# A change to a kernel

A Trainium2 kernel in raw Bass. Each change is traced through the code before it is run; then its result is given, and at the end why.

## The inputs

The reference program's inputs, by name, type and shape:

~~~text
L0_attn_x: float32 [4, 1024, 256]
L0_attn_w_attn: float32 [768, 256]
L0_attn_w_proj: float32 [256, 256]
L0_ffn_gate_w: float32 [8, 256]
L0_ffn_gate_b: float32 [8]
L0_ffn_expert_bias: float32 [8]
L0_ffn_w1: float32 [8, 256, 1024]
L0_ffn_b1: float32 [8, 1024]
L0_ffn_w2: float32 [8, 1024, 256]
L0_ffn_b2: float32 [8, 256]
~~~

## The kernel

This version passes the check below. Parts that the changes do not touch are left out, as marked.

~~~python
from contextlib import ExitStack
import concourse.bass as bass
from concourse import mybir
F32 = mybir.dt.float32
F16 = mybir.dt.float16
BF16 = mybir.dt.bfloat16
I32 = mybir.dt.int32
ALU = mybir.AluOpType
ACT = mybir.ActivationFunctionType
X_AX = mybir.AxisListType.X
B, T, D = 4, 1024, 256
NT = B * T
NC = NT // 128
CPB = T // 128
H = 16
E = 8
# ... lines 17 to 23 stand in the diff
        self.sem, self.count, self.items, self.seen = sem, 0, [], {}
    def wait(self, *tokens):
        for t in tokens:
# ... lines 27 to 29 left out
            if self.seen.get(id(sem), 0) < v:
                self.seen[id(sem)] = v
                self.items.append(lambda e, sem=sem, v=v: e.wait_ge(sem, v))
    def do(self, fn, *tokens, sig=True):
        self.wait(*tokens)
        if sig:
            self.count += 1
            self.items.append(lambda e: fn(e).then_inc(self.sem, 1))
            return (self.sem, self.count)
        self.items.append(fn)
        return None
    def dma(self, fn, slot, *tokens):
        self.wait(*tokens)
        slot.count += 16
        self.items.append(lambda e: fn(e).then_inc(slot.sem, 16))
        return (slot.sem, slot.count)
# ... lines 46 to 51 left out
def program(nc, x, wall, wp, gb, eb, w1, b1, w2, b2, cst, cst2, tri, out):
    ctx = ExitStack()
    with ctx:
        def sb(name, shape, dt):
            return ctx.enter_context(nc.sbuf_tensor(name, shape, dt))
        def sem(name):
            return ctx.enter_context(nc.semaphore(name))
        def slot(name):
            return Slot(sem(name))
        PS = [ctx.enter_context(nc.psum_tensor(f"ps{i}", [128, 512], F32)) for i in range(8)]
# ... lines 62 to 81 stand in the diff
        mv = sb("mv", [128, 2], F32)
# ... lines 83 to 88 stand in the diff
        B1 = sb("B1", [128, E, 8], F32)
        B1S = sb("B1S", [128, E * 8], F32)
        MX = sb("MX", [128, E, 2], F32)
        MXA = sb("MXA", [128, E, 2], F32)
        BM = sb("BM", [128, E], F32)
        BMA = sb("BMA", [128, E], F32)
        ea = sb("ea", [128, E, 2], I32)
        eb1 = sb("eb1", [128, E], I32)
# ... lines 97 to 106 stand in the diff
        pe, ve, ac, po, sp = (Engine(sem(n)) for n in ("s_pe", "s_ve", "s_ac", "s_po", "s_sp"))
# ... lines 108 to 146 stand in the diff
            a = ve.do(lambda e: e.tensor_scalar(nvi[:, 0:1], nv[:, 0:1].bitcast(I32), 1, None,
                                                ALU.logical_shift_right), a)
            a = ve.do(lambda e: e.tensor_scalar(rs[:, :].bitcast(I32), nvi[:, 0:1], -1.0, float(0x5f3759df),
                                                ALU.mult, ALU.add), a)
            for _ in range(3):
                a = po.do(lambda e: e.tensor_scalar(nv[:, 1:2], rs[:, :], rs[:, 0:1], nv[:, 0:1],
                                                    ALU.mult, ALU.mult), a)
# ... lines 154 to 311 stand in the diff
                b = ve.do(lambda e: e.scalar_tensor_tensor(
                    Eh[:, ex:ex + 1], ea[:, ex, 0:1], 9.0, eb1[:, ex:ex + 1], ALU.add, ALU.max), a, t_eb1)
                ve.do(lambda e: e.tensor_scalar(ti[:, ex, 0:2], ea[:, ex, :], -1.0, 268.0, ALU.mult, ALU.add))
# ... lines 315 to 321 left out
                ve.do(lambda e: e.tensor_scalar(SC[:, ex, 0:3], ti[:, ex, 0:3], 23, None,
                                                ALU.logical_shift_left), a)
                a = ve.do(lambda e: e.tensor_scalar(TAs[:, ex, :], TAi[:, ex, :], 23, None,
# ... lines 325 to 389 stand in the diff
        TT = VA[:, 768:1024].rearrange("p (e c) -> p e c", e=E)
        PI = VA[:, 1024:1280].rearrange("p (e c) -> p e c", e=E)
        M1 = VA[:, 1280:1312]
# ... lines 393 to 396 left out
        PLI = VA[:, 1440:1472].bitcast(I32)
        NSI = VA[:, 1472:1480].bitcast(I32)
        NSF = VA[:, 1480:1488]
# ... lines 400 to 411 stand in the diff
            return ap.rearrange("p (c o) -> p c o", o=1).broadcast_to((128, ap.shape[1], n))
# ... lines 413 to 420 stand in the diff
        a = ve.do(lambda e: e.tensor_tensor(R2, R2, wt, ALU.mult), a)
        a = ve.do(lambda e: e.tensor_reduce(M2, R2, X_AX, ALU.max), a)
        a = ve.do(lambda e: e.tensor_tensor(O32, bc(M2, E), wt, ALU.is_equal), a)
# ... lines 424 to 426 left out
        a = ve.do(lambda e: e.tensor_copy(TT, PS[0][:, 256:512].rearrange("p (c e) -> p e c", e=E)), b)
        a = ve.do(lambda e: e.tensor_tensor_scan(VA[:, 1024:1280], LC[:, D_RST:D_RST + 256], VA[:, 768:1024], 0.0,
                                                 ALU.mult, ALU.add), a, t_lc)
# ... lines 430 to 436 stand in the diff
        b = ve.do(lambda e: e.tensor_reduce(ESF, GE[:, :, 0:7], X_AX, ALU.add), b)
        t_es = ve.do(lambda e: e.tensor_copy(es[:, :], ESF), b)
        a = ve.do(lambda e: e.tensor_tensor(PI, PI, TT, ALU.subtract))
# ... lines 440 to 445 left out
        ve.do(lambda e: e.tensor_scalar(SLI, POSI, 7, None, ALU.logical_shift_right), a)
        a = ve.do(lambda e: e.tensor_scalar(PLI, POSI, 127, None, ALU.bitwise_and), a)
        a = ve.do(lambda e: e.tensor_copy(M1, SLI), a)
# ... lines 449 to 456 stand in the diff
                                              start=(c == 0), stop=(c == NC - 1)), a, sig=(c == NC - 1))
        a = ve.do(lambda e: e.tensor_scalar(IDF, PS[1][:, NS:2 * NS], 128.0, 4096.0, ALU.mult, ALU.add), b)
# ... lines 459 to 479 stand in the diff
        t_w = tw["w", E - 1]
        reg = {}
        scr_done = tuple(g("st", c) for c in range(NC - 3, NC))
        def gather(s):
            tk["g", s] = po.dma(lambda e: e.indirect_dma_start(
                XG[s % NG], None, scr, bass.IndirectOffsetOnAxis(ids[:, s:s + 1], 0),
# ... lines 486 to 492 stand in the diff
                x16[:, 256:512], xg[:, 0:256], float(2 ** XSH), x16[:, 0:256], ALU.mult, ALU.subtract), a)
            def addb(e):
                r = e.value_load(es[0:1, s:s + 1], min_val=0, max_val=E - 1)
                reg["ve"] = r
                return e.tensor_tensor(RB[s % 3], xg[:, 256:512], B2[:, bass.ds(r * 256, 256)], ALU.add)
            tk["rb", s] = ve.do(addb, t_b2, t_es, g("g", s), g("o", s - 3))
        def pe_tx(s):
# ... lines 500 to 506 stand in the diff
        def pe_g1(s):
            xt = XT16[s % 2]
            def first(e):
# ... lines 510 to 513 left out
            ac.wait(t_es)
# ... lines 515 to 517 left out
            for f in range(8):
                bank = PS[2 * (s % 2) + f // 4]
                dst = bank[:, (f % 4) * 128:(f % 4 + 1) * 128]
                n = 0
                for k in range(2):
                    for wl, xl in ((0, 0), (0, 1), (1, 0)):
                        n += 1
                        off = wl * 2048 + k * 1024 + f * 128
                        a = pe.do(lambda e, off=off, xl=xl, k=k, n=n, dst=dst: e.matmul(
# ... lines 527 to 529 left out
                            sig=(n == 6 and f % 4 == 3))
                if f % 4 == 3:
                    for ff in range(f - 3, f + 1):
                        src = bank[:, (ff % 4) * 128:(ff % 4 + 1) * 128]
                        tk["hr", (s, ff)] = ac.do(lambda e, ff=ff, src=src: e.activation(
                            H32[s % 2][:, ff * 128:(ff + 1) * 128], src, ACT.Relu,
                            bias=B1S[:, bass.ds(reg["ac", s] * 8 + ff, 1)],
                            scale=TAs[:, :, 0][:, bass.ds(reg["ac", s], 1)].bitcast(F32)),
# ... lines 538 to 585 left out
        po.wait(*(g("sc", s) for s in range(NS - 3, NS)))
# ... lines 587 to 592 left out
def kernel(**inputs):
# ... lines 594 to 599 left out
    wall = np.concatenate([inputs["L0_attn_w_attn"], inputs[p + "gate_w"]], 0)
    wall = np.ascontiguousarray(wall.T.reshape(2, 128, 776).transpose(1, 0, 2))
    wp = np.ascontiguousarray(np.asarray(inputs["L0_attn_w_proj"]).T.reshape(2, 128, 256).transpose(1, 0, 2))
    gb = np.ascontiguousarray(np.broadcast_to(np.asarray(inputs[p + "gate_b"])[None], (128, E)))
    eb = np.ascontiguousarray(np.broadcast_to(np.asarray(inputs[p + "expert_bias"])[None], (128, E)))
    w1 = np.ascontiguousarray(np.asarray(inputs[p + "w1"]).reshape(E, 2, 128, F).transpose(0, 2, 1, 3)
                              .reshape(E, 128, 2048))
    w2 = np.ascontiguousarray(np.asarray(inputs[p + "w2"]).reshape(E, 8, 128, D).transpose(0, 2, 1, 3)
                              .reshape(E, 128, 2048))
    b1 = np.ascontiguousarray(np.asarray(inputs[p + "b1"]).reshape(E, 8, 128).transpose(2, 0, 1))
    b2 = np.ascontiguousarray(np.broadcast_to(np.asarray(inputs[p + "b2"]).reshape(1, E * D), (128, E * D)))
    i = np.arange(128)
# ... lines 612 to 620 stand in the diff
    cst2[:, D_P:D_P + 128] = i[None]
    cst2[:, D_C32:D_C32 + 32] = np.arange(32)[None] - 32
    cst2[:, D_RST:D_RST + 256] = (np.arange(256) % 32 != 0)[None]
    tri = (i[:, None] < i[None, :]).astype(np.float32)
# ... lines 625 to 635 left out
~~~

## The check

Each version is built for the chip and then run in the instruction-level simulator with its race detector on. The run must end, and the outputs must be finite and agree with the reference within bounds. A version can fail by a data race, a semaphore race, a deadlock, NaN or inf, wrong values, a read of memory that it has not written, or a refusal by the build. The simulator fills memory that was never written with NaN and refuses most reads of bytes that still belong to an earlier tile. The race detector takes semaphore waits and drains, with what follows from them, as order. Queue order serves between TensorE's matmuls and transposes, except in the row-tile case below; on another engine it does not order a compute instruction's write after an earlier compute instruction's read, whatever the distance. It also counts as data races, when nothing orders them, two engines on one PSUM bank and 32-partition quadrant, reads included; two matmuls from different row tiles of one tiling mode into one bank and quadrant; and two Pool instructions in which different Q7 cores both read or both write the same 16 partitions, the cores being counted from each operand's start partition. A wait on an engine's compute instruction covers its earlier compute instructions. Most reads of SBUF or PSUM bytes last written under another tensor's name are refused, padding included.

## Change 1, to the kernel above

~~~diff
--- before.py
+++ after.py
@@ -17,7 +17,7 @@
 F = 1024
 NS = NT // 128 + E - 1
 XSH = 10
-C_ID, C_MASK, C_BD, C_HM, C_WT, C_SL, C_T, C_N = (0, 128, 256, 384, 392, 400, 439, 440)
+C_ID, C_MASK, C_PM, C_ONE, C_WT, C_SL, C_T, C_N = (0, 128, 256, 290, 298, 306, 345, 346)
 D_RST, D_P, D_C32, D_N = (0, 256, 384, 416)
 class Engine:
     def __init__(self, sem):
@@ -62,20 +62,13 @@
         W = sb("W", [128, E * 8192], F16)
         ST = sb("ST", [128, 4096], F32)
         CT = sb("CT", [128, C_N], F32)
-        XR = [sb(f"XR{i}", [128, 512], F32) for i in range(3)]
-        xT = sb("xT", [128, 2, 128], F32)
-        WA = sb("WA", [128, 2, 776], F32)
-        WP = sb("WP", [128, 2, 256], F32)
-        QK = sb("QK", [128, 512], F32)
-        VB = [sb(f"VB{i}", [128, 16 * 128], F32) for i in range(2)]
-        qkT = sb("qkT", [128, 4, 128], F32)
-        QM = sb("QM", [128, 16, 128], F32)
-        SM = sb("SM", [128, 16, 128], F32)
-        CU = sb("CU", [128, 2, 128], F32)
-        PR = sb("PR", [128, 2, 128], F32)
-        RC = sb("RC", [128, 256], F32)
-        yT = sb("yT", [128, 2, 128], F32)
-        SS = sb("SS", [128, 2, 128], F32)
+        XR = [sb(f"XR{i}", [128, 512], F32) for i in range(4)]
+        xT = [sb(f"xT{i}", [128, 512], F16) for i in range(2)]
+        WA = sb("WA", [128, 2, 2, 776], F16)
+        WP = sb("WP", [128, 2, 2, 256], F16)
+        AR = sb("AR", [128, 7968], F32)
+        T32 = sb("T32", [128, 272], F32)
+        T16 = sb("T16", [128, 3, 272], BF16)
         L = sb("L", [128, NC, E], F32)
         GBE = sb("GBE", [128, 2, E], F32)
         st6 = sb("st6", [128, 6], F32)
@@ -83,6 +76,7 @@
         rs = sb("rs", [128, 1], F32)
         nv = sb("nv", [128, 4], F32)
         nvi = sb("nvi", [128, 1], I32)
+        DN = sb("DN", [128, 16], F32)
         tri16 = sb("tri16", [128, 128], BF16)
         one16 = sb("one16", [128, 128], BF16)
         id16 = sb("id16", [128, 128], F16)
@@ -97,10 +91,30 @@
         Eh = sb("Eh", [128, E], I32)
         ti = sb("ti", [128, E, 4], I32)
         SC = sb("SC", [128, E, 4], I32)
-        TA = sb("TA", [128, E], F32)
-        TG = sb("TG", [128, E], F32)
+        TAi = sb("TAi", [128, E, 2], I32)
+        TAs = sb("TAs", [128, E, 2], I32)
+        ni = sb("ni", [128, 4], I32)
+        nw = sb("nw", [128, 2], F32)
+        SI = sb("SI", [128, 8], I32)
+        SV = sb("SV", [128, 8], I32)
+        EP = sb("EP", [128, 1], F32)
         es = sb("es", [128, NS], I32)
         ids = sb("ids", [128, NS], I32)
+        def ar(a, n, dt=F32):
+            v = AR[:, a:a + n]
+            return v if dt == F32 else v.bitcast(dt)
+        KZ = ar(0, 1024, F16).rearrange("p (j i n) -> p j i n", j=8, i=2)
+        QS = ar(1024, 512, F16).rearrange("p (j n) -> p j n", j=8)
+        SH = ar(1536, 1024, F16).rearrange("p (h n) -> p h n", h=16)
+        SL = ar(2560, 1024, F16).rearrange("p (h n) -> p h n", h=16)
+        S32 = [ar(3584 + 512 * i, 512) for i in range(2)]
+        QK = ar(4608, 512)
+        P16 = ar(6944, 1024, F16)
+        V16 = [ar(5632 + 272 * i, 272, F16).rearrange("p (l h e) -> p l h e", l=2, h=16) for i in range(2)]
+        Y32 = ar(6176, 256)
+        Y16 = ar(6432, 256, F16)
+        yT = ar(6688, 256, F16)
+        X16 = ar(5120, 256, F16)
         scr = nc.dram_tensor("scr", [NT, 512], F32, kind="Internal").ap()
         outr = out.rearrange("b t d -> (b t) d")
         xr = x.rearrange("b t d -> (b t) d")
@@ -108,39 +122,82 @@
         def cc(a, n, p=128):
             return CT[0:p, a:a + n]
         k_ct, k_wa, k_wp, k_sm = slot("k_ct"), slot("k_wa"), slot("k_wp"), slot("k_sm")
-        k_x = [slot(f"k_x{i}") for i in range(3)]
-        k_st = slot("k_st")
-        k_scr = [slot(f"k_scr{i}") for i in range(3)]
+        k_x = [slot(f"k_x{i}") for i in range(4)]
+        k_st = [slot("k_st0"), slot("k_st1")]
+        k_scr = [slot(f"k_scr{i}") for i in range(4)]
         def load_x(c):
-            return sp.dma(lambda e: e.dma_start(XR[c % 3][:, 256:512], xr[c * 128:(c + 1) * 128, :]),
-                          k_x[c % 3], *t_free.get(c, ()))
+            return sp.dma(lambda e: e.dma_start(XR[c % 4][:, 256:512], xr[c * 128:(c + 1) * 128, :]),
+                          k_x[c % 4], *t_free.get(c, ()))
         t_free = {}
         t_x = {}
+        WF = ar(0, 1552).rearrange("p (k n) -> p k n", k=2)
+        WPF = ar(1552, 512).rearrange("p (k n) -> p k n", k=2)
+        SQ = ar(2064, 1552).rearrange("p (k n) -> p k n", k=2)
+        SQP = ar(3616, 512).rearrange("p (k n) -> p k n", k=2)
+        TRI = ar(4128, 128)
+        ONF = ar(4256, 128)
         t_x[0] = load_x(0)
+        t_wa = sp.dma(lambda e: e.dma_start(WF, wall), k_wa)
         t_ct = sp.dma(lambda e: e.dma_start(CT[:, :], cst), k_ct)
-        t_wa = sp.dma(lambda e: e.dma_start(WA[:, :, :], wall), k_wa)
         t_x[1] = load_x(1)
-        t_gb = sp.dma(lambda e: e.dma_start(GBE[:, 0, :], gb), k_sm)
-        t_eb = sp.dma(lambda e: e.dma_start(GBE[:, 1, :], eb), k_sm)
+        t_wp = sp.dma(lambda e: e.dma_start(WPF, wp), k_wp)
+        t_tr = sp.dma(lambda e: e.dma_start(TRI, tri), slot("k_tri"))
+        sp.dma(lambda e: e.dma_start(GBE[:, 0, :], gb), k_sm)
+        sp.dma(lambda e: e.dma_start(GBE[:, 1, :], eb), k_sm)
         t_b1 = sp.dma(lambda e: e.dma_start(B1[:, :, :], b1), k_sm)
-        t_wp = sp.dma(lambda e: e.dma_start(WP[:, :, :], wp), k_wp)
-        z0 = po.do(lambda e: e.memset(VB[0][:, :], 0.0))
-        z1 = po.do(lambda e: e.memset(VB[1][:, :], 0.0))
-        t_zv = [z0, z1]
+        def load_w(ex, i, *tokens):
+            return sp.dma(lambda e: e.dma_start(ST[:, i * 2048:(i + 1) * 2048], (w1, w2)[i][ex]),
+                          k_st[i], *tokens)
+        t_st = [load_w(0, 0), load_w(0, 1)]
+        t_onef = po.do(lambda e: e.memset(ONF, 1.0))
+        t_id16 = po.do(lambda e: e.tensor_copy(id16[:, :], cc(C_ID, 128)), t_ct)
         t_one = po.do(lambda e: e.memset(one16[:, :], 1.0))
-        t_tr = sp.dma(lambda e: e.dma_start(QM[:, 0, :], tri), slot("k_tri"))
-        t_tri = po.do(lambda e: e.tensor_copy(tri16[:, :], QM[:, 0, :]), t_tr)
-        t_id16 = po.do(lambda e: e.tensor_copy(id16[:, :], cc(C_ID, 128)), t_ct)
-        def load_w(ex, *tokens):
-            a = sp.dma(lambda e: e.dma_start(ST[:, 0:2048], w1[ex]), k_st, *tokens)
-            b = sp.dma(lambda e: e.dma_start(ST[:, 2048:4096], w2[ex]), k_st)
-            return b
-        t_st = load_w(0)
+        t_tri = po.do(lambda e: e.tensor_copy(tri16[:, :], TRI), t_tr)
+        for i in range(2):
+            po.do(lambda e, i=i: e.memset(V16[i][:, 0, :, 16:17], 1.0))
+            t_v1 = po.do(lambda e, i=i: e.memset(V16[i][:, 1, :, 16:17], 0.0))
+        a = ve.do(lambda e: e.tensor_tensor(SQ, WF, WF, ALU.mult), t_wa)
+        b = ve.do(lambda e: e.tensor_tensor(SQP, WPF, WPF, ALU.mult), t_wp)
+        for n0, n1, bank in ((0, 512, 0), (512, 776, 1)):
+            for k in range(2):
+                pe.do(lambda e, k=k, n0=n0, n1=n1, bank=bank: e.matmul(
+                    PS[bank][:, 0:n1 - n0], ONF, SQ[:, k, n0:n1], start=(k == 0), stop=(k == 1)),
+                    a, t_onef, sig=False)
+        for k in range(2):
+            a = pe.do(lambda e, k=k: e.matmul(PS[2][:, 0:256], ONF, SQP[:, k, :], start=(k == 0), stop=(k == 1)),
+                      b, sig=(k == 1))
+        ve.do(lambda e: e.tensor_reduce(nv[:, 0:1], PS[0][:, :], X_AX, ALU.max), a)
+        a1 = ve.do(lambda e: e.tensor_reduce(nv[:, 1:2], PS[1][:, 0:264], X_AX, ALU.max), a)
+        ve.do(lambda e: e.tensor_reduce(nw[:, 1:2], PS[2][:, 0:256], X_AX, ALU.max), a)
+        a = ve.do(lambda e: e.tensor_tensor(nw[:, 0:1], nv[:, 0:1], nv[:, 1:2], ALU.max), a1)
+        a = ve.do(lambda e: e.tensor_scalar(ni[:, 0:2], nw[:, :].bitcast(I32), 23, None,
+                                            ALU.logical_shift_right), a)
+        a = ve.do(lambda e: e.tensor_scalar(ni[:, 0:2], ni[:, 0:2], 20, 240, ALU.max, ALU.min), a)
+        a = ve.do(lambda e: e.tensor_scalar(ni[:, 0:2], ni[:, 0:2], 1.0, None, ALU.add), a)
+        a = ve.do(lambda e: e.tensor_scalar(ni[:, 0:2], ni[:, 0:2], 1, None, ALU.logical_shift_right), a)
+        a = ve.do(lambda e: e.tensor_scalar(ni[:, 2:3], ni[:, 0:1], 59, None, ALU.max), a)
+        ve.do(lambda e: e.tensor_scalar(SI[:, 0:2], ni[:, 0:2], -1.0, 205.0, ALU.mult, ALU.add), a)
+        ve.do(lambda e: e.tensor_scalar(SI[:, 2:3], ni[:, 2:3], -1.0, 200.0, ALU.mult, ALU.add))
+        ve.do(lambda e: e.tensor_scalar(SI[:, 3:4], ni[:, 0:1], 39.0, None, ALU.add))
+        ve.do(lambda e: e.scalar_tensor_tensor(SI[:, 4:5], ni[:, 0:1], 112.0, ni[:, 2:3], ALU.add, ALU.subtract))
+        a = ve.do(lambda e: e.scalar_tensor_tensor(SI[:, 5:6], ni[:, 2:3], -24.0, ni[:, 1:2], ALU.add, ALU.add))
+        t_sv = ve.do(lambda e: e.tensor_scalar(SV[:, 0:6], SI[:, 0:6], 23, None, ALU.logical_shift_left), a)
+        def sv(i):
+            return SV[:, i:i + 1].bitcast(F32)
+        a = ve.do(lambda e: e.tensor_scalar(EP[:, :], sv(2), sv(2), 1e-6 * 2.0 ** -19, ALU.mult, ALU.mult), t_sv)
+        t_ep = a
+        a = ac.do(lambda e: e.activation(WA[:, 0, :, :], WF, ACT.Copy, scale=sv(0)), t_sv)
+        t_wah = ve.do(lambda e: e.scalar_tensor_tensor(WA[:, 1, :, :], WF, sv(0), WA[:, 0, :, :],
+                                                       ALU.mult, ALU.subtract), a)
+        a = ac.do(lambda e: e.activation(WP[:, 0, :, :], WPF, ACT.Copy, scale=sv(1)))
+        t_wph = ve.do(lambda e: e.scalar_tensor_tensor(WP[:, 1, :, :], WPF, sv(1), WP[:, 0, :, :],
+                                                       ALU.mult, ALU.subtract), a)
+        t_kz = po.do(lambda e: e.memset(ar(0, 1024), 0.0), t_wah)
         tk = {}
         def g(what, c):
             return tk.get((what, c))
-        def stage_norm(c):
-            xb = XR[c % 3]
+        def norm_a(c):
+            xb = XR[c % 4]
             a = ve.do(lambda e: e.bn_stats(st6[:, :], xb[:, 256:512]), t_x[c])
             a = ve.do(lambda e: e.bn_aggr(mv[:, :], st6[:, :]), a)
             a = ve.do(lambda e: e.tensor_scalar(nv[:, 0:1], mv[:, 1:2], 1e-5, None, ALU.add), a)
@@ -154,158 +211,185 @@
                 a = po.do(lambda e: e.tensor_scalar(nv[:, 2:3], nv[:, 1:2], -0.5, 1.5, ALU.mult, ALU.add), a)
                 a = po.do(lambda e: e.tensor_tensor(rs[:, :], rs[:, :], nv[:, 2:3], ALU.mult), a)
             tk["rs", c] = a
-        def stage_xn(c):
-            xb = XR[c % 3]
-            tk["xn", c] = ve.do(lambda e: e.tensor_scalar(
+        def norm_b(c):
+            xb = XR[c % 4]
+            a = ve.do(lambda e: e.tensor_scalar(
                 xb[:, 0:256], xb[:, 256:512], mv[:, 0:1], rs[:, 0:1], ALU.subtract, ALU.mult),
-                tk["rs", c])
+                g("rs", c), *t_free.get(c, ()))
+            a = ac.do(lambda e: e.activation(X16[:, 0:256], xb[:, 0:256], ACT.Copy, scale=float(2 ** XSH)),
+                      a, g("pxT", c - 1))
+            tk["x16", c] = ve.do(lambda e: e.scalar_tensor_tensor(
+                X16[:, 256:512], xb[:, 0:256], float(2 ** XSH), X16[:, 0:256], ALU.mult, ALU.subtract), a)
+        b7 = PS[7][:, :].bitcast(F16)
         def pe_xt(c):
+            for i in range(4):
+                a = pe.do(lambda e, i=i: e.transpose(b7[:, i * 128:(i + 1) * 128],
+                                                     X16[:, i * 128:(i + 1) * 128], id16[:, :]),
+                          g("x16", c), t_id16, g("yT", c - 2), sig=(i == 3))
+            tk["pxT", c] = a
+            tk["xT", c] = ac.do(lambda e: e.activation(xT[c % 2][:, :], b7[:, 0:512], ACT.Copy),
+                                a, g("pvg", c - 2))
+        def x_w(c, dst, n0, n1, *tokens):
+            n = 0
             for k in range(2):
-                a = pe.do(lambda e, k=k: e.transpose(PS[7][:, k * 128:(k + 1) * 128],
-                                                     XR[c % 3][:, k * 128:(k + 1) * 128], cc(C_ID, 128)),
-                          g("xn", c), t_ct, g("res", c - 2), g("xT", c - 1), sig=(k == 1))
-            tk["pxT", c] = a
-            tk["xT", c] = ac.do(lambda e: e.activation(
-                xT[:, :, :], PS[7][:, 0:256].rearrange("p (k n) -> p k n", k=2), ACT.Copy),
-                a, g("pvg", c - 1))
+                for xl, wl in ((0, 0), (0, 1), (1, 0)):
+                    n += 1
+                    a = pe.do(lambda e, k=k, xl=xl, wl=wl, n=n: e.matmul(
+                        dst, xT[c % 2][:, xl * 256 + k * 128:xl * 256 + (k + 1) * 128], WA[:, wl, k, n0:n1],
+                        start=(n == 1), stop=(n == 6)), t_wah, g("xT", c), *tokens, sig=(n == 6))
+            return a
         def pe_qk(c):
-            for k in range(2):
-                a = pe.do(lambda e, k=k: e.matmul(PS[0][:, :], xT[:, k, :], WA[:, k, 0:512],
-                                                  start=(k == 0), stop=(k == 1)),
-                          t_wa, g("xT", c), g("qk", c - 1), sig=(k == 1))
-            tk["pqk", c] = a
-            tk["re", c] = ac.do(lambda e: e.activation(QK[:, :], PS[0][:, :], ACT.Relu), a,
-                                g("pqT", c - 1), g("pst", c - 1))
-            tk["ex", c] = ac.do(lambda e: e.activation(PS[0][:, :], PS[0][:, :], ACT.Exp), tk["re", c])
-            tk["qk", c] = ve.do(lambda e: e.scalar_tensor_tensor(
-                QK[:, :], PS[0][:, :], 1.0, QK[:, :], ALU.min, ALU.add), tk["ex", c])
+            tk["pqk", c] = a = x_w(c, PS[0][:, :], 0, 512, g("kz", c - 1))
+            b = ac.do(lambda e: e.activation(QK, PS[0][:, :], ACT.Relu, scale=sv(3)), a, g("plo", c - 1))
+            b = ac.do(lambda e: e.activation(PS[0][:, :], PS[0][:, :], ACT.Exp, scale=sv(3)), b)
+            b = ve.do(lambda e: e.scalar_tensor_tensor(QK, PS[0][:, :], 1.0, QK, ALU.min, ALU.add), b)
+            tk["phi", c] = b
+            qv = QK.rearrange("p (a o d) -> p a o d", a=32, o=1)
+            q_, k_ = qv[:, 0:16], qv[:, 16:32]
+            qd = P16[:, 0:1024].rearrange("p (a l u d) -> p a l u d", a=16, l=2, u=2)
+            kd = P16[:, 1024:2048].rearrange("p (a u l d) -> p a l u d", a=16, l=2, u=2)
+            bk = b
+            for nm, src, dst in (("k", k_, kd), ("q", q_, qd)):
+                src = src.broadcast_to((128, 16, 2, 16))
+                b = ac.do(lambda e, src=src, dst=dst: e.activation(dst[:, :, 0], src, ACT.Copy, scale=sv(2)), bk,
+                          g("pst", c - 1), g("ptr", c - 1))
+                tk["plo", c] = tk["plo" + nm, c] = ve.do(lambda e, src=src, dst=dst: e.scalar_tensor_tensor(
+                    dst[:, :, 1], src, sv(2), dst[:, :, 0], ALU.mult, ALU.subtract), b)
         def pe_vg(c):
-            for k in range(2):
-                a = pe.do(lambda e, k=k: e.matmul(PS[1][:, 0:264], xT[:, k, :], WA[:, k, 512:776],
-                                                  start=(k == 0), stop=(k == 1)),
-                          g("xT", c), g("lg", c - 1), sig=(k == 1))
-            tk["pvg", c] = a
-            vb = VB[c % 2]
-            for q in range(2):
-                dst = vb[:, q * 1024:(q + 1) * 1024]
-                dst = bass_diag(dst)
-                b = ve.do(lambda e, q=q, dst=dst: e.tensor_copy(
-                    dst, PS[1][:, q * 128:(q + 1) * 128].rearrange("p (h e) -> p h e", h=8)),
-                    a, t_zv[c % 2], g("ppv", c - 2), g("pst", c - 2))
-            tk["v", c] = b
-            tk["lg", c] = ve.do(lambda e: e.tensor_tensor(L[:, c, :], PS[1][:, 256:264], GBE[:, 0, :], ALU.add),
-                                t_gb, t_b1)
-        def bass_diag(ap):
-            return ap.rearrange("p (h e) -> p h e", h=8)[:, :, 0:16]
+            tk["pvg", c] = a = x_w(c, PS[1][:, 0:264], 512, 776, g("lg", c - 1))
+            v = V16[c % 2]
+            pv = PS[1][:, 0:256].rearrange("p (h e) -> p h e", h=16)
+            b = ac.do(lambda e: e.activation(v[:, 0, :, 0:16], pv, ACT.Copy, scale=sv(4)), a, t_v1,
+                      g("ppv", (c - 2, 3)), g("pst", c - 2))
+            tk["v", c] = ve.do(lambda e: e.scalar_tensor_tensor(v[:, 1, :, 0:16], pv, sv(4), v[:, 0, :, 0:16],
+                                                                ALU.mult, ALU.subtract), b)
+            tk["lg", c] = ve.do(lambda e: e.scalar_tensor_tensor(
+                L[:, c, :], PS[1][:, 256:264], sv(3), GBE[:, 0, :], ALU.mult, ALU.add), t_b1)
+        def stack(j, kk):
+            return P16[:, kk * 1024 + j * 128:kk * 1024 + (j + 1) * 128]
+        b0 = PS[0][:, :].bitcast(F16)
+        b2_ = PS[2][:, :].bitcast(F16)
         def pe_tr(c):
-            for i in range(4):
-                a = pe.do(lambda e, i=i: e.transpose(PS[2][:, i * 128:(i + 1) * 128],
-                                                     QK[:, i * 128:(i + 1) * 128], cc(C_ID, 128)),
-                          g("qk", c), g("qm0", c - 1), g("qkT", c - 1), sig=(i == 3))
-            tk["pqT", c] = a
-            tk["qkT", c] = ac.do(lambda e: e.activation(
-                qkT[:, :, :], PS[2][:, :].rearrange("p (k n) -> p k n", k=4), ACT.Copy),
-                a, g("ppv", c - 1), g("cum", c - 1), g("pr", c - 1))
-            qa = qkT[:, 0:1, :].broadcast_to((128, 8, 128))
-            hm = cc(C_HM, 8).rearrange("p (h o) -> p h o", o=1).broadcast_to((128, 8, 128))
-            tk["qm0", c] = ve.do(lambda e: e.tensor_tensor(QM[:, 0:8, :], qa, hm, ALU.mult),
-                                 tk["qkT", c], g("psc", c - 1), t_tri)
-            for h in range(8):
-                b = ac.do(lambda e, h=h: e.activation(QM[:, 8 + h, :], qkT[:, 1, :], ACT.Copy,
-                                                      scale=cc(C_HM + h, 1)), tk["qkT", c], g("psc", c - 1),
-                          sig=(h == 7))
-            tk["qm1", c] = b
-            for q in range(2):
-                init = 0.0 if c % CPB == 0 else CL[:, q:q + 1]
-                tk["cum", c] = ve.do(lambda e, q=q, init=init: e.tensor_tensor_scan(
-                    CU[:, q, :], onef[:, :], qkT[:, 2 + q, :], init, ALU.mult, ALU.add),
-                    t_onef, g("cl", c - 1), g("pr", c - 1))
-            tk["cl", c] = ve.do(lambda e: e.tensor_copy(CL[:, :], CU[:, :, 127]), tk["cum", c])
-            tk["pr", c] = po.do(lambda e: e.tensor_tensor(PR[:, :, :], CU[:, :, :], qkT[:, 0:2, :], ALU.mult),
-                                tk["cum", c], tk["qkT", c], g("pden", c - 1))
+            for j in range(8):
+                a = pe.do(lambda e, j=j: e.transpose(b0[:, j * 128:(j + 1) * 128], stack(j, 1), id16[:, :]),
+                          g("plo", c), sig=(j == 7))
+            kv = b0.rearrange("p (j n) -> p j n", j=8)
+            b = ve.do(lambda e: e.tensor_copy(KZ[0:64, :, 0, :], kv[0:64, :, :]), a, g("psc", (c - 1, 3)), t_kz)
+            tk["kz", c] = ve.do(lambda e: e.tensor_copy(KZ[64:128, :, 1, :], kv[64:128, :, :]))
+            for j in range(8):
+                a = pe.do(lambda e, j=j: e.transpose(b2_[:, j * 128:(j + 1) * 128], stack(j, 0), id16[:, :]),
+                          g("plo", c), g("res", c - 2), sig=(j == 7))
+            tk["ptr", c] = a
+            tk["qs", c] = ac.do(lambda e: e.activation(QS, b2_.rearrange("p (j n) -> p j n", j=8), ACT.Copy), a,
+                                g("psc", (c - 1, 3)), g("pin", c - 1))
         def pe_sc(c, i):
             bank = PS[3 + i % 2]
-            gr = i // 2
-            a = pe.do(lambda e: e.matmul(bank[:, :], qkT[:, 2 + gr, :],
-                                         QM[:, 4 * i:4 * i + 4, :].rearrange("p h n -> p (h n)"),
-                                         start=True, stop=True),
-                      g("qkT", c), g("qm0", c) if gr == 0 else g("qm1", c), t_tri,
-                      g("sm", (c, i - 2)) if i >= 2 else g("sm", (c - 1, i + 2)))
-            if i == 3:
-                tk["psc", c] = a
+            for q in range(4):
+                h = 4 * i + q
+                a = pe.do(lambda e, q=q, h=h: e.matmul(bank[:, q * 128:(q + 1) * 128], KZ[:, h // 2, h % 2, :],
+                                                       QS[:, h // 2, :], start=True, stop=True),
+                          g("kz", c), g("qs", c), g("s32", (c, i - 2)) if i >= 2 else g("s32", (c - 1, i + 2)),
+                          sig=(q == 3))
+            tk["psc", (c, i)] = a
             msk = CT[:, C_MASK:C_MASK + 128].rearrange("p (o n) -> p o n", o=1).broadcast_to((128, 4, 128))
-            tk["sm", (c, i)] = ve.do(lambda e: e.tensor_tensor(
-                SM[:, 4 * i:4 * i + 4, :], bank[:, :].rearrange("p (h n) -> p h n", h=4), msk, ALU.mult),
-                a, g("ppv", c - 1))
-        def pe_pv(c, q):
-            first = c % CPB == 0
-            vb = VB[c % 2]
-            dst = PS[5][:, q * 128:(q + 1) * 128]
-            if not first:
-                pe.do(lambda e: e.matmul(dst, SS[:, q, :], qkT[:, q, :], start=True, stop=False),
-                      g("ss", c - 1), g("y", c - 1), sig=False)
-            for h in range(8):
-                hh = 8 * q + h
-                a = pe.do(lambda e, h=h, hh=hh: e.matmul(
-                    dst, vb[:, q * 1024 + h * 112:q * 1024 + h * 112 + 128], SM[:, hh, :],
-                    start=(first and h == 0), stop=(h == 7)),
-                    g("v", c), g("sm", (c, hh // 4)), g("y", c - 1), sig=(h == 7))
-            if q == 1:
-                tk["ppv", c] = a
-        def pe_den(c):
-            a = pe.do(lambda e: e.matmul(PS[5][:, 256:512], cc(C_BD, 128),
-                                         PR[:, :, :].rearrange("p q n -> p (q n)"), start=True, stop=True),
-                      g("pr", c), g("y", c - 1))
-            tk["pden", c] = a
-            b = ve.do(lambda e: e.tensor_scalar(RC[:, :], PS[5][:, 256:512], 1e-6, None, ALU.add),
-                      a, g("ppv", c))
-            b = ve.do(lambda e: e.reciprocal(RC[:, :], RC[:, :]), b)
-            tk["y", c] = ve.do(lambda e: e.tensor_tensor(
-                yT[:, :, :], PS[5][:, 0:256].rearrange("p (q n) -> p q n", q=2),
-                RC[:, :].rearrange("p (q n) -> p q n", q=2), ALU.mult), b, g("ppr", c - 1))
+            s32 = S32[i % 2].rearrange("p (h n) -> p h n", h=4)
+            tk["s32", (c, i)] = a = ve.do(lambda e: e.scalar_tensor_tensor(
+                s32, bank[:, :].rearrange("p (h n) -> p h n", h=4), 2.0 ** -19, msk, ALU.mult, ALU.mult),
+                a, g("sl", (c, i - 2)) if i >= 2 else g("sl", (c - 1, i + 2)))
+            sh, sl = SH[:, 4 * i:4 * i + 4, :], SL[:, 4 * i:4 * i + 4, :]
+            a = ac.do(lambda e: e.activation(sh, s32, ACT.Copy), a, g("ppv", (c - 1, i)))
+            tk["sl", (c, i)] = po.do(lambda e: e.tensor_tensor(sl, s32, sh, ALU.subtract), a)
+        PV = PS[5]
+        def pe_inter(c):
+            if c % CPB == 0:
+                return
+            for j in range(8):
+                for p in range(3):
+                    a = pe.do(lambda e, j=j, p=p: e.matmul(
+                        PV[:, j * 34:(j + 1) * 34], QS[:, j, :], T16[:, p, j * 34:(j + 1) * 34],
+                        start=(j == 0 and p == 0), stop=True, skip_group_check=True),
+                        g("t", c - 1), g("y", c - 1), sig=(j == 7 and p == 2))
+            tk["pin", c] = a
+        def pe_pv(c, i):
+            v = V16[c % 2]
+            for h in range(4 * i, 4 * i + 4):
+                dst = PV[:, h * 17:(h + 1) * 17]
+                for n, (s_, l) in enumerate(((SH, 0), (SH, 1), (SL, 0))):
+                    a = pe.do(lambda e, h=h, s_=s_, l=l, n=n, dst=dst: e.matmul(
+                        dst, s_[:, h, :], v[:, l, h, :],
+                        start=(c % CPB == 0 and h == 0 and n == 0), stop=True, skip_group_check=True),
+                        g("v", c), g("sl", (c, i)), g("y", c - 1), sig=(h % 4 == 3 and n == 2))
+            tk["ppv", (c, i)] = a
+        def finish_y(c):
+            o = PV[:, 0:272].rearrange("p (h e) -> p h e", h=16)
+            d = DN[:, :].rearrange("p (h o) -> p h o", o=1)
+            b = ve.do(lambda e: e.tensor_scalar(d, o[:, :, 16:17], EP[:, 0:1], None, ALU.add), g("ppv", (c, 3)), t_ep)
+            b = ve.do(lambda e: e.reciprocal(DN[:, :], DN[:, :]), b)
+            yv = Y32.rearrange("p (h e) -> p h e", h=16)
+            tk["y", c] = b = ve.do(lambda e: e.tensor_tensor(
+                yv, o[:, :, 0:16], d.broadcast_to((128, 16, 16)), ALU.mult), b, g("y16", c - 1))
+            b = ac.do(lambda e: e.activation(Y16[:, 0:256], Y32, ACT.Copy), b, g("pyT", c - 1))
+            tk["y16", c] = ve.do(lambda e: e.tensor_tensor(Y16[:, 256:512], Y32, Y16[:, 0:256], ALU.subtract), b)
+        def pe_yt(c):
+            for i in range(4):
+                a = pe.do(lambda e, i=i: e.transpose(b7[:, 512 + i * 128:512 + (i + 1) * 128],
+                                                     Y16[:, i * 128:(i + 1) * 128], id16[:, :]),
+                          g("y16", c), g("xT", c + 2), sig=(i == 3))
+            tk["pyT", c] = a
+            tk["yT", c] = ac.do(lambda e: e.activation(yT, b7[:, 512:1024], ACT.Copy), a, g("ppr", c - 1))
+        def pe_proj(c):
+            n = 0
+            for k in range(2):
+                for yl, wl in ((0, 0), (0, 1), (1, 0)):
+                    n += 1
+                    a = pe.do(lambda e, k=k, yl=yl, wl=wl, n=n: e.matmul(
+                        PS[2][:, 0:256], yT[:, yl * 256 + k * 128:yl * 256 + (k + 1) * 128], WP[:, wl, k, :],
+                        start=(n == 1), stop=(n == 6)), t_wph, g("yT", c), g("qs", c + 1), sig=(n == 6))
+            tk["ppr", c] = a
+            xb = XR[c % 4]
+            tk["res", c] = ve.do(lambda e: e.scalar_tensor_tensor(
+                xb[:, 256:512], PS[2][:, 0:256], sv(5), xb[:, 256:512], ALU.mult, ALU.add), a)
+            tk["st", c] = sp.dma(lambda e: e.dma_start(scr[c * 128:(c + 1) * 128, :], xb[:, :]),
+                                 k_scr[c % 4], tk["res", c])
+            t_free[c + 4] = (tk["st", c],)
+            if c + 4 < NC:
+                t_x[c + 4] = load_x(c + 4)
         def pe_state(c):
             if c % CPB == CPB - 1:
                 return
-            for q in range(2):
-                vd = bass_diag(VB[c % 2][:, q * 1024:(q + 1) * 1024])
-                a = pe.do(lambda e, q=q, vd=vd: e.matmul(
-                    PS[6][:, q * 128:(q + 1) * 128], QK[:, 256 + q * 128:384 + q * 128], vd,
-                    start=(c % CPB == 0 and q == 0), stop=True, skip_group_check=True),
-                    g("v", c), g("qk", c), g("ss", c - 1), g("ss", c - 2), sig=(q == 1))
+            v = V16[c % 2]
+            for j in range(8):
+                for l in range(2):
+                    a = pe.do(lambda e, j=j, l=l: e.matmul(
+                        PS[6][:, j * 34:(j + 1) * 34], stack(j, 1), v[:, l, 2 * j:2 * j + 2, :],
+                        start=(c % CPB == 0 and j == 0 and l == 0), stop=True, skip_group_check=True),
+                        g("v", c), g("plo", c), g("t32", c - 1), g("t32", c - 2), sig=(j == 7 and l == 1))
             tk["pst", c] = a
-        def ss_copy(c):
+        def finish_t(c):
             if c % CPB == CPB - 1:
                 return
-            a = g("pst", c)
-            tk["ss", c] = ve.do(lambda e: e.tensor_tensor(
-                SS[:, :, :], PS[6][:, 0:256].rearrange("p (q n) -> p q n", q=2),
-                cc(C_BD, 128).rearrange("p (q n) -> p q n", q=1).broadcast_to((128, 2, 128)), ALU.mult), a, g("ppv", c))
-        def pe_proj(c):
-            for q in range(2):
-                a = pe.do(lambda e, q=q: e.matmul(PS[7][:, 256:512], yT[:, q, :], WP[:, q, :],
-                                                  start=(q == 0), stop=(q == 1)),
-                          t_wp, g("y", c), g("xT", c + 1), sig=(q == 1))
-            tk["ppr", c] = a
-            xb = XR[c % 3]
-            tk["res", c] = ve.do(lambda e: e.tensor_tensor(xb[:, 256:512], xb[:, 256:512],
-                                                           PS[7][:, 256:512], ALU.add), a)
-            tk["st", c] = sp.dma(lambda e: e.dma_start(scr[c * 128:(c + 1) * 128, :], xb[:, :]),
-                                 k_scr[c % 3], tk["res", c])
-            t_free[c + 3] = (tk["st", c], g("pxT", c))
-            if c + 3 < NC:
-                t_x[c + 3] = load_x(c + 3)
+            t4 = T32[:, :].rearrange("p (j n) -> p j n", j=8)
+            mm = CT[:, C_PM:C_PM + 34].rearrange("p (o n) -> p o n", o=1).broadcast_to((128, 8, 34))
+            tk["t32", c] = a = ve.do(lambda e: e.scalar_tensor_tensor(
+                t4, PS[6][:, 0:272].rearrange("p (j n) -> p j n", j=8), 2.0 ** -19, mm, ALU.mult, ALU.mult),
+                g("pst", c), g("t", c - 1))
+            a = ac.do(lambda e: e.activation(T16[:, 0, :], T32[:, :], ACT.Copy), a, g("pin", c))
+            a = ve.do(lambda e: e.tensor_tensor(T32[:, :], T32[:, :], T16[:, 0, :], ALU.subtract), a)
+            a = ac.do(lambda e: e.activation(T16[:, 1, :], T32[:, :], ACT.Copy), a)
+            tk["t", c] = ve.do(lambda e: e.tensor_tensor(T16[:, 2, :], T32[:, :], T16[:, 1, :], ALU.subtract), a)
         tw = {}
         def weights(c):
-            nonlocal t_st
             ex, ph = c // 4, c % 4
             o = ex * 8192
-            if ph == 0:
-                for i in range(2):
-                    a = ve.do(lambda e, i=i: e.tensor_reduce(MX[:, ex, i:i + 1], ST[:, i * 2048:(i + 1) * 2048],
-                                                             X_AX, ALU.max, apply_absolute_value=True), t_st)
-                tw["max"] = po.do(lambda e: e.partition_all_reduce(
-                    MXA[:, ex, :], MX[:, ex, :], 128, bass.bass_isa.ReduceOp.max), a)
-            if ph == 1:
+            if ph < 2:
+                i = ph
+                a = ve.do(lambda e, i=i: e.tensor_reduce(MX[:, ex, i:i + 1], ST[:, i * 2048:(i + 1) * 2048],
+                                                         X_AX, ALU.max, apply_absolute_value=True), t_st[i])
+                if ph == 1:
+                    tw["max"] = po.do(lambda e: e.partition_all_reduce(
+                        MXA[:, ex, :], MX[:, ex, :], 128, bass.bass_isa.ReduceOp.max), a)
+                return
+            if ph == 2:
                 a = ve.do(lambda e: e.tensor_scalar(ea[:, ex, :], MXA[:, ex, :].bitcast(I32), 23, None,
                                                     ALU.logical_shift_right), tw["max"])
                 a = ve.do(lambda e: e.tensor_scalar(ea[:, ex, :], ea[:, ex, :], 80, 240, ALU.max, ALU.min), a)
@@ -325,65 +409,73 @@
                                                     ALU.logical_shift_left), a)
                 tw["sc"] = ve.do(lambda e: e.tensor_scalar(
                     B1S[:, ex * 8:(ex + 1) * 8], B1[:, ex, :], SC[:, ex, 2:3].bitcast(F32), None, ALU.mult), a)
-            if ph in (1, 2):
-                i = ph - 1
-                src = ST[:, i * 2048:(i + 1) * 2048]
-                s = SC[:, ex, i:i + 1].bitcast(F32)
-                hi = W[:, o + i * 4096:o + i * 4096 + 2048]
-                lo = W[:, o + i * 4096 + 2048:o + i * 4096 + 4096]
-                a = ac.do(lambda e: e.activation(hi, src, ACT.Copy, scale=s), tw["sc"])
-                a = ve.do(lambda e: e.scalar_tensor_tensor(lo, src, s, hi, ALU.mult, ALU.subtract), a)
-                tw["w", ex] = a
-            if ph == 2 and ex + 1 < E:
-                t_st = load_w(ex + 1, tw["w", ex])
-        onef = sb("onef", [128, 128], F32)
-        CL = sb("CL", [128, 2], F32)
-        TAi = sb("TAi", [128, E, 2], I32)
-        TAs = sb("TAs", [128, E, 2], I32)
-        t_onef = po.do(lambda e: e.memset(onef[:, :], 1.0))
+            i = ph - 2
+            src = ST[:, i * 2048:(i + 1) * 2048]
+            s = SC[:, ex, i:i + 1].bitcast(F32)
+            hi = W[:, o + i * 4096:o + i * 4096 + 2048]
+            lo = W[:, o + i * 4096 + 2048:o + i * 4096 + 4096]
+            a = ac.do(lambda e: e.activation(hi, src, ACT.Copy, scale=s), tw["sc"], t_st[i])
+            a = ve.do(lambda e: e.scalar_tensor_tensor(lo, src, s, hi, ALU.mult, ALU.subtract), a)
+            tw["w", ex] = a
+            if ex + 1 < E:
+                t_st[i] = load_w(ex + 1, i, a)
         a = ve.do(lambda e: e.tensor_reduce(BM[:, :], B1[:, :, :], X_AX, ALU.max, apply_absolute_value=True), t_b1)
         a = po.do(lambda e: e.partition_all_reduce(BMA[:, :], BM[:, :], 128, bass.bass_isa.ReduceOp.max), a)
         a = ve.do(lambda e: e.tensor_scalar(eb1[:, :], BMA[:, :].bitcast(I32), 23, None,
                                             ALU.logical_shift_right), a)
         a = ve.do(lambda e: e.tensor_scalar(eb1[:, :], eb1[:, :], 80, 240, ALU.max, ALU.min), a)
         t_eb1 = ve.do(lambda e: e.tensor_scalar(eb1[:, :], eb1[:, :], 1.0, None, ALU.add), a)
-        stage_norm(0)
-        stage_xn(0)
+        norm_a(0)
+        norm_b(0)
+        t_x[2] = load_x(2)
+        t_x[3] = load_x(3)
         pe_xt(0)
+        norm_a(1)
         pe_qk(0)
+        norm_b(1)
         pe_vg(0)
         pe_tr(0)
-        stage_norm(1)
-        stage_xn(1)
-        t_x[2] = load_x(2)
         for c in range(NC):
             nxt = c + 1 < NC
-            if nxt and c > 0:
-                stage_xn(c + 1)
+            if nxt:
+                pe_xt(c + 1)
             pe_sc(c, 0)
+            if c:
+                pe_pv(c - 1, 2)
             pe_sc(c, 1)
-            if c > 0:
-                pe_proj(c - 1)
-            pe_sc(c, 2)
-            pe_sc(c, 3)
+            if c:
+                pe_pv(c - 1, 3)
+                finish_y(c - 1)
             pe_state(c)
             if nxt:
-                pe_xt(c + 1)
-            pe_pv(c, 0)
-            if nxt:
                 pe_qk(c + 1)
-            pe_pv(c, 1)
-            ss_copy(c)
-            pe_den(c)
-            if nxt:
-                pe_tr(c + 1)
+            pe_sc(c, 2)
             if nxt:
                 pe_vg(c + 1)
             if c + 2 < NC:
-                stage_norm(c + 2)
+                norm_a(c + 2)
+            pe_sc(c, 3)
+            if c:
+                pe_yt(c - 1)
+            pe_inter(c)
+            finish_t(c)
+            pe_pv(c, 0)
+            if c:
+                pe_proj(c - 1)
+            if c + 2 < NC:
+                norm_b(c + 2)
+            pe_pv(c, 1)
+            if nxt:
+                pe_tr(c + 1)
             weights(c)
-        pe_proj(NC - 1)
-        VA = VB[0]
+        c = NC - 1
+        pe_pv(c, 2)
+        pe_pv(c, 3)
+        finish_y(c)
+        pe_yt(c)
+        pe_proj(c)
+        VA = ST[:, 0:2048]
+        VX = ST[:, 2048:4096]
         R1 = VA[:, 0:256].rearrange("p (c e) -> p c e", e=E)
         R2 = VA[:, 256:512].rearrange("p (c e) -> p c e", e=E)
         O32 = VA[:, 512:768].rearrange("p (c e) -> p c e", e=E)
@@ -400,12 +492,12 @@
         CSF = VA[:, 1488:1496]
         BAS = VA[:, 1496:1504]
         O16 = VA[:, 1504:1632].bitcast(BF16)
-        GE = VB[1][:, 0:NS * 8].rearrange("p (s e) -> p s e", e=8)
-        ESF = VB[1][:, 320:320 + NS]
-        IDF = VB[1][:, 384:384 + NS]
-        EQS = VB[1][:, 512:512 + 32 * NS // 2].bitcast(BF16).rearrange("p (c s) -> p c s", c=32)
-        AO = SM[:, :, :].rearrange("p h n -> p (h n)").bitcast(BF16).rearrange("p (c n) -> p c n", c=32)
-        BO = QM[:, :, :].rearrange("p h n -> p (h n)").bitcast(BF16)[:, 0:32 * 2 * NS].rearrange(
+        GE = VX[:, 0:NS * 8].rearrange("p (s e) -> p s e", e=8)
+        ESF = VX[:, 320:320 + NS]
+        IDF = VX[:, 384:384 + NS]
+        EQS = VX[:, 512:512 + 32 * NS // 2].bitcast(BF16).rearrange("p (c s) -> p c s", c=32)
+        AO = ar(1536, 2048).bitcast(BF16).rearrange("p (c n) -> p c n", c=32)
+        BO = ar(3584, 1248).bitcast(BF16)[:, 0:32 * 2 * NS].rearrange(
             "p (c s) -> p c s", c=32)
         wt = cc(C_WT, 8).rearrange("p (o e) -> p o e", o=1).broadcast_to((128, NC, E))
         def bc(ap, n):
@@ -413,8 +505,8 @@
         def bm(ap, n):
             return ap.rearrange("p (o c) -> p o c", o=1).broadcast_to((128, n, ap.shape[1]))
         LC = VA[:, 1632:2048]
-        t_lc = sp.dma(lambda e: e.dma_start(LC, cst2), slot("k_lc"), g("ppv", NC - 2), g("pst", NC - 2))
-        fence = (g("ppv", NC - 1), g("y", NC - 1), g("lg", NC - 1), g("pst", NC - 1))
+        t_lc = sp.dma(lambda e: e.dma_start(LC, cst2), slot("k_lc"), tw["w", E - 1])
+        fence = (g("lg", NC - 1), tw["w", E - 1])
         a = ve.do(lambda e: e.tensor_tensor(R1, L[:, :, :], bm(GBE[:, 1, :], NC), ALU.add), *fence)
         a = ve.do(lambda e: e.tensor_reduce(M1, R1, X_AX, ALU.max), a)
         a = ve.do(lambda e: e.tensor_tensor(R2, R1, bc(M1, E), ALU.is_equal), a)
@@ -430,7 +522,7 @@
         a = ve.do(lambda e: e.tensor_scalar(NSI, PI[:, :, NC - 1], 127.0, None, ALU.add), a)
         a = ve.do(lambda e: e.tensor_scalar(NSI, NSI, 7, None, ALU.logical_shift_right), a)
         a = ve.do(lambda e: e.tensor_copy(NSF, NSI), a)
-        a = ve.do(lambda e: e.tensor_tensor_scan(CSF, onef[:, 0:8], NSF, 0.0, ALU.mult, ALU.add), a)
+        a = ve.do(lambda e: e.tensor_tensor_scan(CSF, cc(C_ONE, 8), NSF, 0.0, ALU.mult, ALU.add), a)
         a = ve.do(lambda e: e.tensor_tensor(BAS, CSF, NSF, ALU.subtract), a)
         a = ve.do(lambda e: e.tensor_scalar(BAS, BAS, 128.0, None, ALU.mult), a)
         b = ve.do(lambda e: e.tensor_tensor(GE, bc(cc(C_SL, NS), 8), bm(CSF, NS), ALU.is_ge), a)
@@ -449,8 +541,9 @@
         a = ve.do(lambda e: e.tensor_copy(M2, PLI), a)
         a = ve.do(lambda e: e.tensor_tensor(EQS, bm(cc(C_SL, NS), NC), bc(M1, NS), ALU.is_equal), a)
         a1 = ve.do(lambda e: e.tensor_tensor(AO, bm(LC[:, D_P:D_P + 128], NC), bc(M2, 128), ALU.is_equal),
-                   g("psc", NC - 1))
-        ve.do(lambda e: e.tensor_scalar(BO[:, :, 0:NS], EQS, cc(C_T, 1), None, ALU.mult), a)
+                   g("ppv", (NC - 1, 3)))
+        ve.do(lambda e: e.tensor_scalar(BO[:, :, 0:NS], EQS, cc(C_T, 1), None, ALU.mult), a,
+              g("sl", (NC - 1, 3)))
         a = ve.do(lambda e: e.tensor_tensor(BO[:, :, NS:2 * NS], EQS, bc(LC[:, D_C32:D_C32 + 32], NS), ALU.mult), a)
         for c in range(NC):
             b = pe.do(lambda e, c=c: e.matmul(PS[1][:, 0:2 * NS], AO[:, c, :], BO[:, c, :],
@@ -459,21 +552,19 @@
         a = ve.do(lambda e: e.tensor_tensor(IDF, IDF, PS[1][:, 0:NS], ALU.add), a)
         t_ids = ve.do(lambda e: e.tensor_copy(ids[:, :], IDF), a)
         NG = 4
-        Qf = QM[:, :, :].rearrange("p h n -> p (h n)")
-        Sf = SM[:, :, :].rearrange("p h n -> p (h n)")
-        XG = [Qf[:, i * 512:(i + 1) * 512] for i in range(4)]
-        X16 = [Sf[:, i * 256:(i + 1) * 256].bitcast(F16) for i in range(2)]
-        XT16 = [Sf[:, 512 + i * 256:768 + i * 256].bitcast(F16) for i in range(2)]
-        OUT = [Sf[:, 1024 + i * 256:1280 + i * 256] for i in range(3)]
-        RB = [VB[1][:, i * 256:(i + 1) * 256] for i in range(3)]
+        XG = [ar(i * 512, 512) for i in range(4)]
+        B2 = ar(2048, 2048)
+        OUT = [ar(4096 + i * 256, 256) for i in range(3)]
+        RB = [ar(4864 + i * 256, 256) for i in range(3)]
+        XH16 = [ar(5632 + i * 256, 256, F16) for i in range(2)]
+        XT16 = [ar(6144 + i * 256, 256, F16) for i in range(2)]
         H32 = [ST[:, i * 1024:(i + 1) * 1024] for i in range(2)]
         HH = [ST[:, 2048 + i * 512:2560 + i * 512].bitcast(F16) for i in range(2)]
         HL = [ST[:, 3072 + i * 512:3584 + i * 512].bitcast(F16) for i in range(2)]
-        B2 = VB[0]
         k_b2 = slot("k_b2")
         k_g = [slot(f"k_g{i}") for i in range(4)]
         k_o = [slot(f"k_o{i}") for i in range(3)]
-        t_b2 = sp.dma(lambda e: e.dma_start(B2[:, :], b2), k_b2, t_ids)
+        t_b2 = sp.dma(lambda e: e.dma_start(B2, b2), k_b2, t_ids)
         t_z = []
         for i in range(4):
             t_z.append(ve.do(lambda e, i=i: e.memset(XG[i], 0.0), b))
@@ -486,7 +577,7 @@
                 bounds_check=NT - 1, oob_is_err=False), k_g[s % NG],
                 t_ids, t_z[s % NG], *scr_done, g("xs", s - NG), g("rb", s - NG))
         def split_x(s):
-            xg, x16 = XG[s % NG], X16[s % 2]
+            xg, x16 = XG[s % NG], XH16[s % 2]
             a = ac.do(lambda e: e.activation(x16[:, 0:256], xg[:, 0:256], ACT.Copy, scale=float(2 ** XSH)),
                       g("g", s), g("ptx", s - 2))
             tk["xs", s] = ve.do(lambda e: e.scalar_tensor_tensor(
@@ -500,7 +591,7 @@
             pt = PS[6][:, 0:256].bitcast(F16)
             for i in range(4):
                 a = pe.do(lambda e, i=i: e.transpose(pt[:, i * 128:(i + 1) * 128],
-                                                     X16[s % 2][:, i * 128:(i + 1) * 128], id16[:, :]),
+                                                     XH16[s % 2][:, i * 128:(i + 1) * 128], id16[:, :]),
                           t_id16, g("xs", s), g("tx", s - 1), sig=(i == 3))
             tk["ptx", s] = a
             tk["tx", s] = ac.do(lambda e: e.activation(XT16[s % 2], pt, ACT.Copy), a, g("pg1", s - 2))
@@ -612,9 +703,8 @@
     cst = np.zeros((128, C_N), np.float32)
     cst[:, C_ID:C_ID + 128] = np.eye(128)
     cst[:, C_MASK:C_MASK + 128] = i[None, :] >= i[:, None]
-    bd = (i[:, None] // 16) == (i[None, :] // 16)
-    cst[:, C_BD:C_BD + 128] = bd
-    cst[:, C_HM:C_HM + 8] = (i[:, None] // 16) == np.arange(8)[None]
+    cst[:, C_PM:C_PM + 34] = (i[:, None] // 64) == (np.arange(34)[None] // 17)
+    cst[:, C_ONE:C_ONE + 8] = 1.0
     cst[:, C_WT:C_WT + 8] = 8 - np.arange(8)[None]
     cst[:, C_SL:C_SL + NS] = np.arange(NS)[None]
     cst2 = np.zeros((128, D_N), np.float32)
~~~

### Trace

**Step 1. Inventory, in diff order.**
- Constants: `C_BD`, `C_HM` go; `C_PM` (34 columns at 256) and `C_ONE` (8 at 290) come; `C_N` = 346.
- Buffers: `XR` grows to 4. `xT`, `WA`, `WP` become F16. `AR` (7968 words), `T32`, `T16`, `DN`, `ni`, `nw`, `SI`, `SV`, `EP` are new. `VB`, `QM`, `SM` and others go.
- Semaphores: `k_x` and `k_scr` grow from 3 to 4, `k_st` splits in two.
- Setup: weight norms through PS[0..2], power-of-two scales, hi/lo weights.
- Chunk functions: PS[7] and PS[2] and PS[0] as F16 for transposes, PS[3]/PS[4] scores, PS[5] output, PS[6] state.
- `weights`: phases 0 to 3.
- Main loop: new order, pv parts 2 and 3 delayed by one trip.
- Routing and expert phase: scratch moves to `ST` and `AR`.
- Host: new `cst` columns.

**Step 2. Space.** In the block from `XR` to `SS`, the removed buffers and old sizes held 57408 bytes. The same group now holds 8192+2048+6208+2048+31872+1088+1632 = 53088. No space problem arises. AR cuts: KZ 0-1024, QS to 1536, SH to 2560, SL to 3584, S32 to 4608, QK to 5120, X16 to 5376, V16 5632-6176, Y32 to 6432, Y16 to 6688, yT to 6944, P16 to 7968. They are disjoint.

**Step 3. Does setup scratch in AR survive until its last read?** WF (0-1552) is last read by `t_wah`; the KZ memset waits for it. WPF lies under SH, whose first ACT write follows a VectorE token later than `t_wph`. ONF and TRI lie under S32[1]; VectorE has waited for the norm matmuls and for `t_kz`, which follows `t_tri` on Pool. The second weight ACTIVATE carries no token, but `t_sv` follows the SQP work, which waited `t_wp`.

**Step 4. Scales.** With h the half exponent, `sv(0)` = 2^(78-h) and x is scaled 2^10; `sv(3)` = 2^(h-88) undoes both. `sv(4)` gives v·2^(73-h'). `sv(5)` = 2^(h'+h2-151) undoes 73-h' and 78-h2. EP carries sv(2)² and 2^-19, as the scores do. Magnitudes stay near 2^15, inside F16.

**Step 5. Do the stacked layouts match?** q rows are hi,hi,lo,lo (`a l u d`), k rows hi,lo,hi,lo (`a u l d`), so all four products appear. KZ keeps head 2j in partitions 0-63 and 2j+1 in 64-127, the rest zero from the memset. `C_PM` compares row//64 with column//17, matching 34 columns per pair.

**Step 6. PSUM.** PS[5], c=1: `pe_inter` starts only at j=0, p=0; the Trainium skill's PSUM page states that this clears the bank's bits, so later columns overwrite once and then add. At c=8 the first pv matmul does so. Both wait `g("y", c - 1)`. PS[6] starts at c=0, 8, 16, 24; at c=8 `g("t32", 6)` closes the read.

**Step 7. PS[7].** `pe_xt(c+1)` asks for `g("yT", c-1)`, which is not yet traced, so it yields nothing. Is the real hazard, yT(c-2) read by ACT, covered? `pe_proj(c-2)` waited for it on TensorE one trip before. `pe_yt(c-1)` waits `xT(c+1)`, already traced.

**Step 8. PS[2].** `pe_tr(1)` has no res token, but `pe_sc(0,0)` waited `qs(0)`. At the tail `pe_proj(31)` gets no `qs(32)`; `pe_yt(31)` waits `y16(31)`, a VectorE token after res(30). That closes.

**Step 9. Other reuse.** S32 waits the `sl` two back. SL's Pool write follows ACT, which waited `ppv(c-1,i)`. At c=8 T32 has no `t(7)`, yet `pst(8)` follows `pin(7)`, which waited t(6). V16 for c+1 waits `ppv(c-1,3)`, traced in the same trip before `pe_vg(c+1)`. DN is protected since pv(c) waited y(c-1).

**Step 10. Weights.** Slot i of ST is reloaded only after `a`, the VectorE residual that waited ACT. At c=31 phase 3 leaves `tw["w",7]`, on which the cst2 load into ST waits.

**Step 11. Late AR use.** AO waits `ppv(31,3)`, BO `sl(31,3)`. XG memsets wait the id matmuls `b`; B2 waits `t_ids`; XH16 and XT16 come after gathers that wait `t_ids`, behind `pe_yt(31)` on TensorE.

**Step 12. XR and scr, four slots.** The store is `tk["st", c] = sp.dma(... scr[c * 128:(c + 1) * 128, :] ..., k_scr[c % 4], ...)`.
- c=0: slot 0, value 16; `t_free[4]` carries it, and `load_x(4)` and `norm_b(4)` wait.
- c=27: slot 3, value 112; `t_free[31]`, waited by `load_x(31)`.
- c=28: slot 0, value 128; `t_free[32]`; 32 < 32 is false, so no load, and no `norm_b(32)` exists.
- c=29, 30, 31: slots 1, 2, 3, value 128 each.

**Step 13. Who waits for st(28) before the gather?** The unchanged line reads `scr_done = tuple(g("st", c) for c in range(NC - 3, NC))`, hence 29, 30 and 31 only. With three slots the last store of every slot was in that range. Now slot 0's final value 128 is in no wait. The last wait on that slot is for 112, from st(24).

The gather reads `scr` by runtime indices, and rows 3584 to 3711 belong to chunk 28. Its tokens are `t_ids`, `t_z`, `scr_done` and older gather users. `t_ids` derives from L, not from the store. Does st(29) imply st(28)? Both are issued from SP, but the DMA page of the Trainium skill says that completion is not FIFO per issuing engine, and that a DMA reading what an earlier DMA wrote needs that DMA's own semaphore. The lines left out near 587-592 come after the gathers are built and cannot order them.

So no wait names the DRAM write at chunk 28 ahead of the gather's read.

**Step 14. Weighing.** The rest closes: norms, PSUM starts, recycling of AR and the tail waits. The wait on the store of chunk 28 is absent on every schedule, even if the data lands in time in the simulator. Forecast: the race detector reports the store of chunk 28 to `scr` against the indirect gather. Wrong values are the lesser possibility, since the store would usually have landed.

Verdict before the run: it fails with a data race (chance of passing: 6 in 100).

### Result

The version was refused by the build.

~~~text
AssertionError: scalar_tensor_tensor: in0 lowers to [[7968, 128], [16, 16], [0, 2], [1, 16]], which has 3 free dimensions of more than one element; the compiler back end takes at most two besides the partition dimension (contiguous dimensions merge: slice or rearrange the operand so that they do, or issue one scalar_tensor_tensor per outer index) (the compiler back end: "ScalarTensorTensor instruction requires 2D or 3D inputs")
  line 680, in program: block.vector(ve.run)
  line 48, in run: f(e)
  line 37, in <lambda>: self.items.append(lambda e: fn(e).then_inc(self.sem, 1))
  line 256, in <lambda>: tk["plo", c] = tk["plo" + nm, c] = ve.do(lambda e, src=src, dst=dst: e.scalar_tensor_tensor(
~~~

## Trying a fix

The message names the VectorE residual in `pe_qk`. Its in0 is `src`, a slice of `QK` broadcast to (128, 16, 2, 16). Row step 7968 is the width of `AR`; [16, 16] walks the sixteen heads, [0, 2] repeats each, [1, 16] walks its elements. A step of 0 merges with neither neighbour, so three free dimensions remain where `scalar_tensor_tensor` takes two. The change set this off with the doubled hi/lo layout; step 5 checked only its values. The repair can write both copies with at most two free dimensions: one instruction per `u`, both after the ACT token, with `plo` naming the later one. That keeps the layout for `q` and `k`. The other printed calls of this operation have at most two. Beside the refusal stands the point of step 13: the store of chunk 28 is missing from `scr_done`; the patch widens its range to four slots.

~~~diff
--- before.py
+++ after.py
@@ -254,6 +254,7 @@
                 b = ac.do(lambda e, src=src, dst=dst: e.activation(dst[:, :, 0], src, ACT.Copy, scale=sv(2)), bk,
                           g("pst", c - 1), g("ptr", c - 1))
-                tk["plo", c] = tk["plo" + nm, c] = ve.do(lambda e, src=src, dst=dst: e.scalar_tensor_tensor(
-                    dst[:, :, 1], src, sv(2), dst[:, :, 0], ALU.mult, ALU.subtract), b)
+                for u in range(2):
+                    tk["plo", c] = tk["plo" + nm, c] = ve.do(lambda e, src=src, dst=dst, u=u: e.scalar_tensor_tensor(
+                        dst[:, :, 1, u], src[:, :, u], sv(2), dst[:, :, 0, u], ALU.mult, ALU.subtract), b)
         def pe_vg(c):
             tk["pvg", c] = a = x_w(c, PS[1][:, 0:264], 512, 776, g("lg", c - 1))
@@ -571,5 +572,5 @@
         t_w = tw["w", E - 1]
         reg = {}
-        scr_done = tuple(g("st", c) for c in range(NC - 3, NC))
+        scr_done = tuple(g("st", c) for c in range(NC - 4, NC))
         def gather(s):
             tk["g", s] = po.dma(lambda e: e.indirect_dma_start(
~~~

With `u` fixed, in0 merges to one run of 256 elements, while the output and in1 keep two free dimensions. The two instructions write disjoint bytes, and a wait on the later covers the earlier. `scr_done` now holds the last store of all four slots. Left as risks are the ACT copies, which keep three free dimensions, the F16 with BF16 matmul in `pe_inter`, and numerical or ordering faults that the refusal hid. Passing is somewhat likelier than not. Chance of passing: 70 in 100.

The patched version passed the check.

The pass confirms that one `scalar_tensor_tensor` per `u` is accepted, and that the ACT copies and the F16 with BF16 matmul pass the check; the patched version was not run on a chip. The patch cures the fault and gives up nothing of the layout, at the price of two more VectorE instructions per chunk.

## Why change 1 failed

The rule comes from the message: a `scalar_tensor_tensor` operand may have at most two free dimensions besides the partition dimension, after contiguous ones merge. Before the change the residual calls had plain operands and no doubled copies. The point of step 13 has its own rule on the DMA page: for a DMA that reads what an earlier DMA wrote, wait on the first DMA's completion semaphore. With three `XR` slots the three final stores were the last of every slot; with four slots that takes four.

On a chip. The build refuses this version, so no program exists and nothing reaches a chip.

The trace in hindsight. Step 5 left out the check that decided; its layout claims hold. It unfolded `a l u d` and `a u l d` to check the values, but never counted the free dimensions of the operands in `dst[:, :, 1], src, sv(2), dst[:, :, 0]`. Legality for VectorE was assumed.

The wait on the store of chunk 28 that step 13 looked for is absent in the printed lines, and the patched version adds it; that no line left out waits for the store of chunk 28 is assumed. The build refused the version first, and the run after that had both hunks. Step 14 was wrong in any case: it said that the rest closes and forecast a data race. The DMA page says that completion is not FIFO per issuing engine, with a later k = 1 DMA after a k = 16 one as its case; the stores of chunks 28 and 29 are both 128-partition DMAs from SP, k = 16, and by the same page each engine's increment lands only after every earlier write from that engine. The recounted space, scale and semaphore numbers in steps 2, 4 and 12 hold.

To carry over. When a change adds a broadcast or a multi-axis view to a `scalar_tensor_tensor`, write out each operand as steps and counts, merge what is contiguous, and check that at most two free dimensions remain.
